# Edge-count build regrouped: nine edge tiles per scatter group, with a new row and chunk shape for the key tiles and a separate step for the source-class histogram

A Trainium2 kernel in raw Bass, reviewed for correctness before it was run.

## The reference

~~~python
import numpy as np
import jax
import jax.numpy as jnp
def _softmax(x, axis=-1):
    return jax.nn.softmax(x, axis=axis)
def _gelu(x):
    return jax.nn.gelu(x, approximate=True)
def _silu(x):
    return jax.nn.silu(x)
def _sigmoid(x):
    return jax.nn.sigmoid(x)
def _layernorm(x, axis=-1, eps=1e-05):
    m = jnp.mean(x, axis=axis, keepdims=True)
    v = jnp.var(x, axis=axis, keepdims=True)
    return (x - m) / jnp.sqrt(v + eps)
def _scatter_add(tgt, idx, src, axis=0):
    return tgt.at[idx].add(src)
def _segment_sum(src, seg, n):
    return jax.ops.segment_sum(src, seg, n)
kernel_name = 'mk_gnn_preln_d4_gnn_r8_6a350a'
def setup_inputs(seed: int=0):
    np.random.seed(seed)
    _w = jnp.asarray
    def _rec_inputs():
        import jax
        import jax.numpy as jnp
        _gk = jax.random.key(seed)
        x = -0.000202 + 1 * jax.random.normal(jax.random.fold_in(_gk, 1), (6250, 128), jnp.float32)
        src = jax.random.randint(jax.random.fold_in(_gk, 2), (100000,), 0, 6250, jnp.int32)
        dst = jnp.minimum((6250 * jax.random.uniform(jax.random.fold_in(_gk, 3), (100000,)) ** 2.0).astype(jnp.int32), 49999)
        _o = jnp.argsort(dst, stable=True)
        src = src[_o]
        dst = dst[_o]
        return (x, src, dst)
    x, src, dst = _rec_inputs()
    def _L0_gnn_setup():
        import jax, jax.numpy as jnp
        import numpy as np
        N = 6250
        E = 100000
        D = 128
        L = 3
        BN_EPS = 1e-05
        def _bn(h, gamma, beta, mean, var):
            return (h - mean) * (gamma * jax.lax.rsqrt(var + BN_EPS)) + beta
        key = jax.random.key(seed)
        ks = jax.random.split(key, 8)
        x = jax.random.normal(ks[0], (N, D), dtype=jnp.float32)
        edge_index = jax.random.randint(ks[1], (2, E), 0, N, dtype=jnp.int32)
        s = 1.0 / np.sqrt(D)
        W1 = jax.random.uniform(ks[2], (L, D, D), jnp.float32, -s, s)
        b1 = jax.random.uniform(ks[3], (L, D), jnp.float32, -s, s)
        W2 = jax.random.uniform(ks[4], (L, D, D), jnp.float32, -s, s)
        b2 = jax.random.uniform(ks[5], (L, D), jnp.float32, -s, s)
        g = jnp.ones((L, 2, D), jnp.float32)
        be = jnp.zeros((L, 2, D), jnp.float32)
        rm = jax.random.normal(ks[6], (L, 2, D), dtype=jnp.float32) * 0.1
        rv = jax.random.uniform(ks[7], (L, 2, D), jnp.float32, 0.5, 1.5)
        return {'x': x, 'edge_index': edge_index, 'W1': W1, 'b1': b1, 'W2': W2, 'b2': b2, 'g': g, 'be': be, 'rm': rm, 'rv': rv}
    _L0_gnn_all = _L0_gnn_setup()
    _L0_gnn_in = {k: v for k, v in _L0_gnn_all.items() if k in ('W1', 'b1', 'W2', 'b2', 'g', 'be', 'rm', 'rv')}
    del _L0_gnn_all
    def _L1_gnn_setup():
        import jax, jax.numpy as jnp
        import numpy as np
        N_NODES = 6250
        N_EDGES = 100000
        DIM = 128
        BN_EPS = 1e-05
        key = jax.random.key(seed)
        ks = jax.random.split(key, 12)
        d = DIM
        s = 1.0 / np.sqrt(d)
        x = jax.random.normal(ks[0], (N_NODES, d), dtype=jnp.float32)
        edge_index = jax.random.randint(ks[1], (2, N_EDGES), 0, N_NODES, dtype=jnp.int64)
        W_msg = jax.random.uniform(ks[2], (d, d), jnp.float32, -s, s)
        b_msg = jax.random.uniform(ks[3], (d,), jnp.float32, -s, s)
        sa = 1.0 / np.sqrt(2 * d)
        W_att = jax.random.uniform(ks[4], (2 * d, 1), jnp.float32, -sa, sa)
        b_att = jax.random.uniform(ks[5], (1,), jnp.float32, -sa, sa)
        W_ih = jax.random.uniform(ks[6], (3 * d, d), jnp.float32, -s, s)
        b_ih = jax.random.uniform(ks[7], (3 * d,), jnp.float32, -s, s)
        W_hh = jax.random.uniform(ks[8], (3 * d, d), jnp.float32, -s, s)
        b_hh = jax.random.uniform(ks[9], (3 * d,), jnp.float32, -s, s)
        gamma = jnp.ones((d,), jnp.float32)
        beta = jnp.zeros((d,), jnp.float32)
        return {'x': x, 'edge_index': edge_index, 'W_msg': W_msg, 'b_msg': b_msg, 'W_att': W_att, 'b_att': b_att, 'W_ih': W_ih, 'b_ih': b_ih, 'W_hh': W_hh, 'b_hh': b_hh, 'gamma': gamma, 'beta': beta}
    _L1_gnn_all = _L1_gnn_setup()
    _L1_gnn_in = {k: v for k, v in _L1_gnn_all.items() if k in ('W_msg', 'b_msg', 'W_att', 'b_att', 'W_ih', 'b_ih', 'W_hh', 'b_hh', 'gamma', 'beta')}
    del _L1_gnn_all
    def _L2_gnn_setup():
        import jax, jax.numpy as jnp
        import numpy as np
        N, E, F, H, L = (6250, 75000, 128, 128, 5)
        key = jax.random.key(seed)
        ks = jax.random.split(key, 16)
        s = 1.0 / np.sqrt(H)
        u = lambda k, shape: jax.random.uniform(k, shape, jnp.float32, -s, s)
        return {'x': jax.random.normal(ks[0], (N, F), jnp.float32), 'edge_index': jax.random.randint(ks[1], (2, E), 0, N, jnp.int64), 'enc_w1': u(ks[2], (H, F)), 'enc_b1': u(ks[3], (H,)), 'enc_w2': u(ks[4], (H, H)), 'enc_b2': u(ks[5], (H,)), 'conv_w': u(ks[6], (L, H, H)), 'gru_wih': u(ks[7], (3 * H, H)), 'gru_whh': u(ks[8], (3 * H, H)), 'gru_bih': u(ks[9], (3 * H,)), 'gru_bhh': u(ks[10], (3 * H,)), 'dec_w1': u(ks[11], (H, H)), 'dec_b1': u(ks[12], (H,)), 'dec_w2': u(ks[13], (F, H)), 'dec_b2': u(ks[14], (F,))}
    _L2_gnn_all = _L2_gnn_setup()
    _L2_gnn_in = {k: v for k, v in _L2_gnn_all.items() if k in ('enc_w1', 'enc_b1', 'enc_w2', 'enc_b2', 'conv_w', 'gru_wih', 'gru_whh', 'gru_bih', 'gru_bhh', 'dec_w1', 'dec_b1', 'dec_w2', 'dec_b2')}
    del _L2_gnn_all
    def _L3_gnn_setup():
        import jax, jax.numpy as jnp
        import numpy as np
        N_NODES = 6250
        N_EDGES = 100000
        D_IN = 128
        D_OUT = 128
        key = jax.random.key(seed)
        k1, k2, k3, k4 = jax.random.split(key, 4)
        node_features = jax.random.normal(k1, (N_NODES, D_IN), dtype=jnp.float32)
        edge_index = jax.random.randint(k2, (2, N_EDGES), 0, N_NODES, dtype=jnp.int64)
        W = jax.random.normal(k3, (D_OUT, D_IN), dtype=jnp.float32) / np.sqrt(D_IN)
        b = jax.random.normal(k4, (D_OUT,), dtype=jnp.float32) * 0.01
        return {'node_features': node_features, 'edge_index': edge_index, 'W': W, 'b': b}
    _L3_gnn_all = _L3_gnn_setup()
    _L3_gnn_in = {k: v for k, v in _L3_gnn_all.items() if k in ('W', 'b')}
    del _L3_gnn_all
    return {'x': x, 'src': src, 'dst': dst, 'L0_gnn_W1': _L0_gnn_in['W1'], 'L0_gnn_b1': _L0_gnn_in['b1'], 'L0_gnn_W2': _L0_gnn_in['W2'], 'L0_gnn_b2': _L0_gnn_in['b2'], 'L0_gnn_g': _L0_gnn_in['g'], 'L0_gnn_be': _L0_gnn_in['be'], 'L0_gnn_rm': _L0_gnn_in['rm'], 'L0_gnn_rv': _L0_gnn_in['rv'], 'L1_gnn_W_msg': _L1_gnn_in['W_msg'], 'L1_gnn_b_msg': _L1_gnn_in['b_msg'], 'L1_gnn_W_att': _L1_gnn_in['W_att'], 'L1_gnn_b_att': _L1_gnn_in['b_att'], 'L1_gnn_W_ih': _L1_gnn_in['W_ih'], 'L1_gnn_b_ih': _L1_gnn_in['b_ih'], 'L1_gnn_W_hh': _L1_gnn_in['W_hh'], 'L1_gnn_b_hh': _L1_gnn_in['b_hh'], 'L1_gnn_gamma': _L1_gnn_in['gamma'], 'L1_gnn_beta': _L1_gnn_in['beta'], 'L2_gnn_enc_w1': _L2_gnn_in['enc_w1'], 'L2_gnn_enc_b1': _L2_gnn_in['enc_b1'], 'L2_gnn_enc_w2': _L2_gnn_in['enc_w2'], 'L2_gnn_enc_b2': _L2_gnn_in['enc_b2'], 'L2_gnn_conv_w': _L2_gnn_in['conv_w'], 'L2_gnn_gru_wih': _L2_gnn_in['gru_wih'], 'L2_gnn_gru_whh': _L2_gnn_in['gru_whh'], 'L2_gnn_gru_bih': _L2_gnn_in['gru_bih'], 'L2_gnn_gru_bhh': _L2_gnn_in['gru_bhh'], 'L2_gnn_dec_w1': _L2_gnn_in['dec_w1'], 'L2_gnn_dec_b1': _L2_gnn_in['dec_b1'], 'L2_gnn_dec_w2': _L2_gnn_in['dec_w2'], 'L2_gnn_dec_b2': _L2_gnn_in['dec_b2'], 'L3_gnn_W': _L3_gnn_in['W'], 'L3_gnn_b': _L3_gnn_in['b']}
def reference(x, src, dst, L0_gnn_W1, L0_gnn_b1, L0_gnn_W2, L0_gnn_b2, L0_gnn_g, L0_gnn_be, L0_gnn_rm, L0_gnn_rv, L1_gnn_W_msg, L1_gnn_b_msg, L1_gnn_W_att, L1_gnn_b_att, L1_gnn_W_ih, L1_gnn_b_ih, L1_gnn_W_hh, L1_gnn_b_hh, L1_gnn_gamma, L1_gnn_beta, L2_gnn_enc_w1, L2_gnn_enc_b1, L2_gnn_enc_w2, L2_gnn_enc_b2, L2_gnn_conv_w, L2_gnn_gru_wih, L2_gnn_gru_whh, L2_gnn_gru_bih, L2_gnn_gru_bhh, L2_gnn_dec_w1, L2_gnn_dec_b1, L2_gnn_dec_w2, L2_gnn_dec_b2, L3_gnn_W, L3_gnn_b):
    import jax
    import jax.numpy as jnp
    def _L0_gnn_ref(x, edge_index, W1, b1, W2, b2, g, be, rm, rv):
        import jax, jax.numpy as jnp
        import numpy as np
        N = 6250
        E = 100000
        D = 128
        L = 3
        BN_EPS = 1e-05
        def _bn(h, gamma, beta, mean, var):
            return (h - mean) * (gamma * jax.lax.rsqrt(var + BN_EPS)) + beta
        src, dst = (edge_index[0], edge_index[1])
        h = x
        for i in range(L):
            agg = jax.ops.segment_sum(h[src], dst, num_segments=N)
            h = h + agg
            h = jnp.maximum(_bn(h @ W1[i] + b1[i], g[i, 0], be[i, 0], rm[i, 0], rv[i, 0]), 0.0)
            h = h @ W2[i] + b2[i]
            h = jnp.maximum(_bn(h, g[i, 1], be[i, 1], rm[i, 1], rv[i, 1]), 0.0)
        return h
    def _L1_gnn_ref(x, edge_index, W_msg, b_msg, W_att, b_att, W_ih, b_ih, W_hh, b_hh, gamma, beta):
        import jax, jax.numpy as jnp
        import numpy as np
        N_NODES = 6250
        N_EDGES = 100000
        DIM = 128
        BN_EPS = 1e-05
        num_nodes, d = x.shape
        src = edge_index[0]
        dst = edge_index[1]
        xs = x[src]
        xd = x[dst]
        att = jax.nn.sigmoid(xs @ W_att[:d] + xd @ W_att[d:] + b_att)
        messages = (xs @ W_msg + b_msg) * att
        aggregated = jax.ops.segment_sum(messages, dst, num_segments=num_nodes)
        gi = aggregated @ W_ih.T + b_ih
        gh = x @ W_hh.T + b_hh
        i_r, i_z, i_n = jnp.split(gi, 3, axis=1)
        h_r, h_z, h_n = jnp.split(gh, 3, axis=1)
        r = jax.nn.sigmoid(i_r + h_r)
        z = jax.nn.sigmoid(i_z + h_z)
        n = jnp.tanh(i_n + r * h_n)
        h_new = (1.0 - z) * n + z * x
        mean = jnp.mean(h_new, axis=0)
        var = jnp.var(h_new, axis=0)
        return gamma * (h_new - mean) * jax.lax.rsqrt(var + BN_EPS) + beta
    def _L2_gnn_ref(x, edge_index, enc_w1, enc_b1, enc_w2, enc_b2, conv_w, gru_wih, gru_whh, gru_bih, gru_bhh, dec_w1, dec_b1, dec_w2, dec_b2):
        import jax, jax.numpy as jnp
        import numpy as np
        N, E, F, H, L = (6250, 75000, 128, 128, 5)
        src, dst = (edge_index[0], edge_index[1])
        n_nodes = x.shape[0]
        h = jnp.maximum(x @ enc_w1.T + enc_b1, 0.0) @ enc_w2.T + enc_b2
        def step(h, w):
            m = h @ w
            agg = jax.ops.segment_sum(m[src], dst, num_segments=n_nodes)
            gi = agg @ gru_wih.T + gru_bih
            gh = h @ gru_whh.T + gru_bhh
            ir, iz, i_n = jnp.split(gi, 3, axis=1)
            hr, hz, h_n = jnp.split(gh, 3, axis=1)
            r = jax.nn.sigmoid(ir + hr)
            z = jax.nn.sigmoid(iz + hz)
            n = jnp.tanh(i_n + r * h_n)
            return ((1.0 - z) * n + z * h, None)
        h, _ = jax.lax.scan(step, h, conv_w)
        h = jnp.maximum(h, 0.0)
        out = jnp.maximum(h @ dec_w1.T + dec_b1, 0.0) @ dec_w2.T + dec_b2
        return jax.nn.sigmoid(out)
    def _L3_gnn_ref(node_features, edge_index, W, b):
        import jax, jax.numpy as jnp
        import numpy as np
        N_NODES = 6250
        N_EDGES = 100000
        D_IN = 128
        D_OUT = 128
        source_nodes = edge_index[0]
        dest_nodes = edge_index[1]
        neighbor_features = node_features[source_nodes]
        aggregated = jax.ops.segment_sum(neighbor_features, dest_nodes, num_segments=node_features.shape[0])
        return aggregated @ W.T + b
    edge_index = jnp.stack([src, dst])
    h = jnp.maximum(_layernorm(x, axis=-1), 0.0)
    x = x + _L0_gnn_ref(h, edge_index, L0_gnn_W1, L0_gnn_b1, L0_gnn_W2, L0_gnn_b2, L0_gnn_g, L0_gnn_be, L0_gnn_rm, L0_gnn_rv)
    h = jnp.maximum(_layernorm(x, axis=-1), 0.0)
    x = x + _L1_gnn_ref(h, edge_index, L1_gnn_W_msg, L1_gnn_b_msg, L1_gnn_W_att, L1_gnn_b_att, L1_gnn_W_ih, L1_gnn_b_ih, L1_gnn_W_hh, L1_gnn_b_hh, L1_gnn_gamma, L1_gnn_beta)
    h = jnp.maximum(_layernorm(x, axis=-1), 0.0)
    x = x + _L2_gnn_ref(h, edge_index, L2_gnn_enc_w1, L2_gnn_enc_b1, L2_gnn_enc_w2, L2_gnn_enc_b2, L2_gnn_conv_w, L2_gnn_gru_wih, L2_gnn_gru_whh, L2_gnn_gru_bih, L2_gnn_gru_bhh, L2_gnn_dec_w1, L2_gnn_dec_b1, L2_gnn_dec_w2, L2_gnn_dec_b2)
    h = jnp.maximum(_layernorm(x, axis=-1), 0.0)
    x = x + _L3_gnn_ref(h, edge_index, L3_gnn_W, L3_gnn_b)
    return x
_drawn_inputs = setup_inputs
def setup_inputs(seed=0):
    import zlib
    import numpy as np
    out = dict(_drawn_inputs(seed))
    spreads = {'L0_gnn_g': (1.0, 0.2),
     'L0_gnn_be': (0.0, 0.1),
     'L1_gnn_gamma': (1.0, 0.6),
     'L1_gnn_beta': (0.0, 0.8)}
    factors = {'L0_gnn_b1': 5.004,
     'L1_gnn_b_msg': 5.509,
     'L1_gnn_W_att': 28.048,
     'L1_gnn_b_ih': 27.179,
     'L1_gnn_W_hh': 4.71,
     'L1_gnn_b_hh': 58.421,
     'L2_gnn_enc_w1': 107.101,
     'L2_gnn_enc_b1': 106.507,
     'L2_gnn_enc_w2': 29.574,
     'L2_gnn_enc_b2': 200.0,
     'L2_gnn_conv_w': 100.074,
     'L2_gnn_gru_wih': 77.832,
     'L2_gnn_gru_whh': 200.0,
     'L2_gnn_gru_bih': 200.0,
     'L2_gnn_gru_bhh': 200.0,
     'L2_gnn_dec_w1': 29.646,
     'L2_gnn_dec_b1': 200.0,
     'L2_gnn_dec_w2': 8.0,
     'L2_gnn_dec_b2': 200.0,
     'L3_gnn_b': 199.904}
    for name, (base, spread) in spreads.items():
        noise = np.random.default_rng([zlib.crc32(name.encode()), seed]).standard_normal(out[name].shape)
        drawn = base * np.exp(spread * noise) if base else spread * noise
        out[name] = jnp.asarray(drawn.astype(out[name].dtype))
    for name, factor in factors.items():
        out[name] = (out[name] * factor).astype(out[name].dtype)
    return out
~~~

## The kernel before

This version passed the check below.

Parts that the change does not touch are left out, as marked.

~~~python
from contextlib import ExitStack, contextmanager
import numpy as np
import concourse.bass as bass
from concourse import mybir
F32 = mybir.dt.float32
BF16 = mybir.dt.bfloat16
F16 = mybir.dt.float16
F32R = mybir.dt.float32r
I32 = mybir.dt.int32
U32 = mybir.dt.uint32
ALU = mybir.AluOpType
ACT = mybir.ActivationFunctionType
N = 6250
E = 100000
D = 128
P = 128
NB = -(-N // P)
NP = NB * P
SLAB_BLOCKS = 7
NSLAB = NB // SLAB_BLOCKS
SLAB = SLAB_BLOCKS * P
CW = 448
NCH = NP // CW
HC = NCH // 2
HALF = HC * CW
SLOTS = 7
LN_EPS = 1e-5
HIGH_BITS = -(1 << 12)
WIDENERS = {"scalar": (0, 0, 3), "vector": (1, 3, 3), "gpsimd": (2, 6, 1)}
assert NB % SLAB_BLOCKS == 0 and NP % CW == 0 and NCH % 2 == 0 and SLAB == 2 * CW and NB % SLOTS == 0
PARTS = [(0, 4), (4, 3)]
SRC_SHIFT = 13
PITCH = 1 << SRC_SHIFT
KEY_BASE = 0x20000000
KEY_MASK = KEY_BASE - 1
GROUP = 8
TROWS = 112
TCH = 7
NT = TROWS * TCH
NG = NT // GROUP
GW = GROUP * P
FULL_T, TAIL = divmod(E, P)
assert NT * P >= E and NP <= PITCH and NG % 2 == 0
FIRST_MARK = 2048
EXACT = 2048
MOST = 61440
PLANES = 3
PLANE_ROWS = NP + 1
FILL_DMAS = 2 * NB + 1
PAD_TARGET = 1024
class Semaphores(dict):
    credited = frozenset()
@contextmanager
def stage(nc, *names, credited=()):
    s = Semaphores((n, nc.alloc_semaphore(f"{n}_{nc.next_id()}")) for n in (*names, *credited))
    s.credited = frozenset(credited)
    for name in credited:
        nc.gpsimd.sem_inc(s[name])
    if credited:
        nc.all_engine_barrier()
    with nc.Block() as block:
        yield block, s
    nc.clear_and_free_semaphores(list(s.values()))
    nc.all_engine_barrier()
def pairs(*names):
    return [f"{n}{u}" for n in names for u in (0, 1)]
def wait(engine, s, name, value):
    engine.wait_ge(s[name], value + (name in s.credited))
    if not isinstance(value, int):
        engine.sem_inc(s["passed"])
def scratch(nc, ctx, name, shape, dt=F32):
    return ctx.enter_context(nc.sbuf_tensor(f"{name}_{nc.next_id()}", shape, dt))
class Chain:
    def __init__(self, engine, sem):
        self.engine, self.sem, self.n = engine, sem, 0
    def add(self, instruction):
        instruction.then_inc(self.sem, 1)
        self.n += 1
        return instruction
    def sync(self):
        self.engine.wait_ge(self.sem, self.n)
    def restart(self):
        self.sync()
        self.engine.sem_clear(self.sem)
        self.n = 0
def build_counts(nc, src, dst, count, more, many):
    keyrow = nc.dram_tensor("keyrow", [NT * P], F32, kind="Internal").ap()
    with ExitStack() as ctx:
        def sb(name, shape, dt):
            return ctx.enter_context(nc.sbuf_tensor(name, shape, dt))
        ident = sb("b_ident", [P, P], F32)
        s_rows = sb("s_rows", [TROWS, TCH, P], I32)
        d_rows = sb("d_rows", [TROWS, TCH, P], I32)
        key_rows = sb("key_rows", [TROWS, TCH, P], I32)
        keyT = sb("keyT", [P, NT], F32)
        low_rows = sb("low_rows", [TROWS, TCH * P], I32)
        classes = sb("classes", [TROWS, TCH * P], BF16)
        ones = sb("ones", [TROWS, TCH * P], BF16)
        ones_sq = sb("ones_sq", [TROWS, P], F32)
        class_i = sb("class_i", [P, P], I32)
        class_no = sb("class_no", [P, P], F32)
        part_hist = sb("part_hist", [TROWS, P], F32)
        largest = sb("largest", [P, 1], F32)
        zeros = sb("zeros", [P, NP], F16)
        order_i = sb("order_i", [P, GROUP, GW], I32)
        weight = sb("weight", [P, GROUP, GW], F32)
        dump_i = sb("dump_i", [P, GROUP], I32)
        dump = sb("dump", [P, GROUP], I32)
        rows = [sb(f"rows{b}", [P, GW], F32) for b in (0, 1)]
        junk = sb("junk", [P, GROUP, GW], BF16)
        acc = sb("acc", [P, GROUP], F32)
        repeated = sb("repeated", [P, GROUP], U32)
        where = sb("where", [P, GROUP], I32)
        index = [sb(f"index{b}", [P, GROUP], U32) for b in (0, 1)]
        amount = [sb(f"amount{b}", [P, GROUP], F16) for b in (0, 1)]
        amount_f32 = [sb(f"amount_f32_{b}", [P, GROUP], F32) for b in (0, 1)]
        ps = ctx.enter_context(nc.psum_tensor("b_ps", [P, 2, 512], F32))
        before_copies = []
        with stage(nc, "pad", "edges", "id0", "id1", "ord", "dve", "keys", "tr", "kout") as (block, s):
            whole = (TCH - 1) * TROWS
            @block.gpsimd
            def _(e):
                e.memset(ident[:, :], 0.0).then_inc(s["id0"], 1)
                wait(e, s, "id0", 1)
                e.affine_select(out=ident[:, :], in_=ident[:, :], compare_op=ALU.not_equal, fill=1.0, base=0,
                                pattern=[[-1, P]], channel_multiplier=1).then_inc(s["id1"], 1)
                e.iota(order_i[:, :, :], pattern=[[P, GROUP], [-1, GW]], base=0, channel_multiplier=1)\
                    .then_inc(s["ord"], 1)
                e.iota(dump_i[:, :], pattern=[[P, GROUP]], base=NP << SRC_SHIFT, channel_multiplier=1)\
                    .then_inc(s["ord"], 1)
                e.iota(class_i[:, :], pattern=[[1, P]], base=0, channel_multiplier=0).then_inc(s["ord"], 1)
            @block.sync
            def _(e):
                for n, (edges, tile) in enumerate(((src, s_rows), (dst, d_rows))):
                    e.dma_start(tile[:, 0:TCH - 1, :], edges[0:whole * P].rearrange("(c p l) -> p c l", p=TROWS, l=P))\
                        .then_inc(s["edges"], 16)
                    wait(e, s, "pad", 2 * n + 2)
                    e.dma_start(tile[0:FULL_T - whole, TCH - 1, :],
                                edges[whole * P:FULL_T * P].rearrange("(p l) -> p l", l=P)).then_inc(s["edges"], 16)
                    e.dma_start(tile[FULL_T - whole:FULL_T - whole + 1, TCH - 1, 0:TAIL],
                                edges[FULL_T * P:E].rearrange("(a l) -> a l", a=1)).then_inc(s["edges"], 16)
                wait(e, s, "keys", 1)
                e.dma_start(keyrow.rearrange("(c p l) -> p c l", p=TROWS, l=P), key_rows[:, :, :].bitcast(F32))\
                    .then_inc(s["kout"], 16)
                wait(e, s, "kout", 16)
            @block.vector
            def _(e):
                ch = Chain(e, s["dve"])
                for tile, value in ((s_rows, NP), (d_rows, PAD_TARGET)):
                    e.memset(tile[:, TCH - 1, :], value).then_inc(s["pad"], 2)
                ch.add(e.memset(zeros[:, :], 0.0))
                ch.add(e.memset(ones[:, :], 1.0))
                ch.add(e.memset(ones_sq[:, :], 1.0))
                wait(e, s, "ord", 3)
                ch.add(e.tensor_copy(class_no[:, :], class_i[:, :]))
                ch.add(e.tensor_scalar(weight[:, :, :], order_i[:, :, :], 0.0, float(FIRST_MARK), ALU.is_gt, ALU.mult))
                ch.add(e.tensor_scalar(dump[:, :], dump_i[:, :], KEY_BASE, None, ALU.bitwise_or))
                ch.sync()
                ch.add(e.tensor_scalar(weight[:, :, :], weight[:, :, :], 1.0, None, ALU.add))
                wait(e, s, "edges", 6 * 16)
                ch.add(e.tensor_scalar(key_rows[:, :, :], s_rows[:, :, :], SRC_SHIFT, KEY_BASE,
                                       ALU.logical_shift_left, ALU.bitwise_or))
                ch.add(e.tensor_scalar(low_rows[:, :], s_rows[:, :, :].rearrange("p c l -> p (c l)"), P - 1, None,
                                       ALU.bitwise_and))
                ch.sync()
                ch.add(e.tensor_copy(classes[:, :], low_rows[:, :]))
                before_copies.append(ch.n)
                e.tensor_tensor(key_rows[:, :, :], key_rows[:, :, :], d_rows[:, :, :], ALU.bitwise_or)\
                    .then_inc(s["keys"], 1)
                for c in range(TCH):
                    wait(e, s, "tr", c + 1)
                    ch.add(e.tensor_copy(keyT[:, c * TROWS:(c + 1) * TROWS], ps[:, c % 2, 0:TROWS]))
                ch.sync()
            @block.tensor
            def _(e):
                wait(e, s, "keys", 1)
                wait(e, s, "id1", 1)
                for c in range(TCH):
                    if c >= 2:
                        wait(e, s, "dve", before_copies[0] + c - 1)
                    e.transpose(ps[:, c % 2, 0:TROWS], key_rows[:, c, :].bitcast(F32), ident[0:TROWS, 0:TROWS])\
                        .then_inc(s["tr"], 1)
        def scatter(counts, fill, amount, histogram=None):
            with stage(nc, "zero", "dve", "hist", "total", "landed", "passed", *pairs("load", "made"),
                       credited=pairs("used", "freed")) as (block, s):
                @block.sync
                def _(e):
                    fill(e, s["zero"])
                    with e.Fori(0, NG // 2) as i:
                        for b in (0, 1):
                            wait(e, s, f"used{b}", i)
                            e.dma_start(rows[b][:, :], keyrow[bass.ds(i * (2 * GW) + b * GW, GW)]
                                        .rearrange("(a l) -> a l", a=1).to_broadcast([P, GW]))\
                                .then_inc(s[f"load{b}"], 16)
                    wait(e, s, "used0", NG // 2)
                    wait(e, s, "used1", NG // 2)
                @block.vector
                def _(e):
                    ch = Chain(e, s["dve"])
                    if histogram is not None:
                        histogram(ch, s)
                    with e.Fori(0, NG // 2) as i:
                        for b in (0, 1):
                            wait(e, s, f"load{b}", i * 16 + 16)
                            col = i * (2 * GROUP) + b * GROUP
                            for t in range(GROUP):
                                ch.add(e.scalar_tensor_tensor(
                                    junk[:, t, :], rows[b][:, :], keyT[:, bass.ds(col + t, 1)],
                                    weight[:, t, :], ALU.is_equal, ALU.mult, accum_out=acc[:, t:t + 1]))
                            ch.add(e.tensor_copy(where[:, :], keyT[:, bass.ds(col, GROUP)].bitcast(I32)))
                            ch.sync()
                            e.sem_inc(s[f"used{b}"])
                            ch.add(e.tensor_scalar(repeated[:, :], acc[:, :], FIRST_MARK - 0.5, None, ALU.is_gt))
                            ch.sync()
                            ch.add(e.copy_predicated(where[:, :], repeated[:, :], dump[:, :]))
                            ch.sync()
                            wait(e, s, f"freed{b}", i)
                            ch.add(e.scalar_tensor_tensor(amount[b][:, :], acc[:, :], FIRST_MARK - 0.5, acc[:, :],
                                                          ALU.is_lt, ALU.mult))
                            ch.add(e.tensor_scalar(index[b][:, :], where[:, :].bitcast(U32), KEY_MASK, None,
                                                   ALU.bitwise_and))
                            ch.sync()
                            e.sem_inc(s[f"made{b}"])
                        ch.restart()
                if histogram is not None:
                    @block.tensor
                    def _(e):
                        wait(e, s, "hist", 1)
                        e.matmul(ps[:, 0, 0:P], ones_sq[:, :], part_hist[:, :], start=True, stop=True)\
                            .then_inc(s["total"], 1)
                @block.gpsimd
                def _(e):
                    e.wait_ge(s["zero"], 16 * FILL_DMAS)
                    with e.Fori(0, NG // 2) as i:
                        for b in (0, 1):
                            wait(e, s, f"made{b}", i + 1)
                            for t in range(GROUP):
                                e.indirect_dma_start(
                                    out=counts, out_offset=bass.IndirectOffsetOnAxis(ap=index[b][:, t:t + 1], axis=0),
                                    in_=amount[b][:, t:t + 1], in_offset=None, compute_op=ALU.add)\
                                    .then_inc(s["landed"], 16)
                            wait(e, s, "landed", i * (2 * GROUP * 16) + (b + 1) * GROUP * 16)
                            e.sem_inc(s[f"freed{b}"])
        def filler(table):
            def fill(e, sem):
                zero = zeros[:, :].bitcast(table.dtype)
                e.dma_start(table[NP:NP + 1, :].rearrange("a (p t) -> (a p) t", p=16), zero[0:16, 0:PITCH // 16])\
                    .then_inc(sem, 16)
                with e.Fori(0, NB) as k:
                    for h in (0, 1):
                        e.dma_start(table[bass.ds(k * P, P), h * HALF:(h + 1) * HALF], zero[:, 0:HALF])\
                            .then_inc(sem, 16)
            return fill
        def find_many(ch, s):
            e = ch.engine
            with e.Fori(0, P // GROUP) as i:
                for t in range(GROUP):
                    ch.add(e.scalar_tensor_tensor(
                        junk[0:TROWS, 0, 0:TCH * P], classes[:, :], class_no[0:TROWS, bass.ds(i * GROUP + t, 1)],
                        ones[:, :], ALU.is_equal, ALU.mult, accum_out=acc[0:TROWS, t:t + 1]))
                    ch.sync()
                ch.add(e.tensor_copy(part_hist[:, bass.ds(i * GROUP, GROUP)], acc[0:TROWS, :]))
                ch.restart()
            e.sem_inc(s["hist"])
            e.wait_ge(s["total"], 1)
            ch.add(e.tensor_reduce(largest[:, :], ps[:, 0, 0:P], mybir.AxisListType.X, ALU.max)); ch.sync()
            ch.add(e.tensor_scalar(many, largest[:, :], EXACT - 0.5, None, ALU.is_gt))
            ch.restart()
        first = count.rearrange("(s t) o -> s (t o)", t=PITCH)
        scatter(count, filler(first), amount, histogram=find_many)
        flag = nc.values_load(many[0:1, 0:1], min_val=0, max_val=1)
        with nc.If(flag > 0):
            exact = nc.dram_tensor("exact", [PLANE_ROWS * PITCH, 1], F32, kind="Internal").ap()
            table = exact.rearrange("(s t) o -> s (t o)", t=PITCH)
            scatter(exact, filler(table), amount_f32)
            wide = [sb(f"wide{u}", [P, HALF // 2], F32) for u in (0, 1)]
            cut = [[sb(f"cut{u}_{p}", [P, HALF // 2], F16) for p in range(PLANES)] for u in (0, 1)]
            with nc.Fori(0, NB) as k:
                with nc.Fori(0, 2) as h:
                    def piece(t, row, u):
                        return t[bass.ds(k * P + row, P), bass.ds(h * HALF + u * (HALF // 2), HALF // 2)]
                    with stage(nc, "dve", "stored", *pairs("load", "cut")) as (block, s):
                        @block.sync
                        def _(e):
                            for u in (0, 1):
                                e.dma_start(wide[u][:, :], piece(table, 0, u)).then_inc(s[f"load{u}"], 16)
                            for u in (0, 1):
                                wait(e, s, f"cut{u}", 1)
                                for p in range(PLANES):
                                    to = piece(first, 0, u) if p == 0 else piece(more, (p - 1) * NP, u)
                                    e.dma_start(to, cut[u][p][:, :])\
                                        .then_inc(s["stored"], 16)
                            wait(e, s, "stored", 2 * PLANES * 16)
                        @block.vector
                        def _(e):
                            ch = Chain(e, s["dve"])
                            for u in (0, 1):
                                w = wide[u][:, :]
                                wait(e, s, f"load{u}", 16)
                                ch.add(e.tensor_scalar(cut[u][0][:, :], w, float(MOST), None, ALU.min)); ch.sync()
                                for p in range(1, PLANES):
                                    ch.add(e.tensor_tensor(w, w, cut[u][p - 1][:, :], ALU.subtract)); ch.sync()
                                    ch.add(e.tensor_copy(cut[u][p][:, :], w)); ch.sync()
                                e.sem_inc(s[f"cut{u}"])
        return flag
class Net:
    def __init__(self, nc, ctx, count, more, many):
        self.nc, self.ctx, self.more, self.many = nc, ctx, more, many
        self.count = count.rearrange("(s t) o -> s (t o)", t=PITCH)
        sb = self.sb
        self.hT = sb("hT", [P, NP])
        self.aggT = sb("aggT", [P, NP])
        self.xN = sb("xN", [P, NP])
        self.hN = sb("hN", [P, NP + HALF])
        self.ring = sb("ring", [P, SLOTS, HALF], F16)
        self.ident = sb("ident", [P, P])
        self.zero = sb("zero", [P, CW], BF16)
        self.eps = sb("eps", [P, 1])
        self.part = [sb(f"part{u}", [P, nb * P]) for u, (_, nb) in enumerate(PARTS)]
        self.ps = ctx.enter_context(nc.psum_tensor("ps", [P, 8, 512], F32))
    def sb(self, name, shape, dt=F32):
        return self.ctx.enter_context(self.nc.sbuf_tensor(name, shape, dt))
    def room(self, n):
        return self.hN[:, n * CW:(n + 1) * CW]
    def setup(self, x, matrices, vectors, directs):
        nc, P_ = self.nc, P
        full = (N // P) * P
        nm = len(matrices)
        self.wT = self.sb("wT", [P, nm, P])
        with ExitStack() as tmp:
            raw = self.ring[:, 0:3, :].rearrange("p s t -> p (s t)").bitcast(F32)[:, 0:nm * P]\
                .rearrange("p (m t) -> p m t", t=P)
            with stage(nc, "id0", "cst", "x0", "x1", "w", "v", "tr", "cp") as (block, s):
                @block.gpsimd
                def _(e):
                    e.memset(self.ident[:, :], 0.0).then_inc(s["id0"], 1)
                    wait(e, s, "id0", 1)
                    e.affine_select(out=self.ident[:, :], in_=self.ident[:, :], compare_op=ALU.not_equal, fill=1.0,
                                    base=0, pattern=[[-1, P]], channel_multiplier=1).then_inc(s["cst"], 1)
                    e.memset(self.zero[:, :], 0.0).then_inc(s["cst"], 1)
                    e.memset(self.eps[:, :], LN_EPS).then_inc(s["cst"], 1)
                    wait(e, s, "cst", 3)
                @block.sync
                def _(e):
                    e.dma_start(self.xN[:, 0:full].rearrange("p (k f) -> p k f", f=D),
                                x[0:full, :].rearrange("(k p) f -> p k f", p=P)).then_inc(s["x1"], 16)
                    for i, m in enumerate(matrices):
                        e.dma_start(raw[:, i, :], m).then_inc(s["w"], 16)
                    wait(e, s, "x0", 1)
                    e.dma_start(self.xN[0:N - full, full:NP], x[full:N, :]).then_inc(s["x1"], 16)
                    with nc.allow_non_contiguous_dma(reason="vectors of 128 words, one to a partition"):
                        for tile, v in vectors:
                            e.dma_start(tile, v).then_inc(s["v"], 16)
                    for tile, v in directs:
                        e.dma_start(tile, v).then_inc(s["v"], 16)
                    wait(e, s, "x1", 32)
                    wait(e, s, "v", 16 * (len(vectors) + len(directs)))
                @block.vector
                def _(e):
                    e.memset(self.xN[:, full:NP], 0.0).then_inc(s["x0"], 1)
                    for i in range(nm):
                        wait(e, s, "tr", i + 1)
                        e.tensor_copy(self.wT[:, i, :], self.ps[:, i % 8, 0:P]).then_inc(s["cp"], 1)
                    wait(e, s, "cp", nm)
                @block.tensor
                def _(e):
                    wait(e, s, "cst", 3)
                    wait(e, s, "w", 16 * nm)
                    for i in range(nm):
                        if i >= 8:
                            wait(e, s, "cp", i - 7)
                        e.transpose(self.ps[:, i % 8, 0:P], raw[:, i, :], self.ident[:, :]).then_inc(s["tr"], 1)
    @staticmethod
    def rsqrt(ch, y, var, root, t):
        e = ch.engine
        ch.add(e.reciprocal(y, root)); ch.sync()
        ch.add(e.tensor_tensor(t, y, y, ALU.mult)); ch.sync()
        ch.add(e.scalar_tensor_tensor(t, var, LN_EPS, t, ALU.add, ALU.mult)); ch.sync()
        ch.add(e.tensor_scalar(t, t, -0.5, 1.5, ALU.mult, ALU.add)); ch.sync()
        ch.add(e.tensor_tensor(y, y, t, ALU.mult)); ch.sync()
    def norm(self, add):
        nc, ps = self.nc, self.ps
        names = ["passed", "dve", "stats", "root"] + pairs("cut", "normed")
        credited = pairs(*["turned", "added"] * add, "turned_h", "stored")
        with ExitStack() as tmp, stage(nc, *names, credited=credited) as (block, s):
            rest = [scratch(nc, tmp, f"rest{u}", [P, nb * P]) for u, (_, nb) in enumerate(PARTS)]
            stats = [scratch(nc, tmp, f"stats{u}", [P, nb, 6]) for u, (_, nb) in enumerate(PARTS)]
            mv_slab = scratch(nc, tmp, "mv_slab", [P, SLAB_BLOCKS, 2])
            mv = scratch(nc, tmp, "mv", [P, 2 * NB])
            mean, var = (mv[:, :].rearrange("p (k t) -> p k t", t=2)[:, :, n] for n in (0, 1))
            root = scratch(nc, tmp, "root", [P, NB])
            inv = scratch(nc, tmp, "inv", [P, NB])
            tmp1 = scratch(nc, tmp, "tmp1", [P, NB])
            def cols(i, u):
                b0, nb = PARTS[u]
                return bass.ds(i * SLAB + b0 * P, nb * P)
            if add:
                @block.gpsimd
                def _(e):
                    with e.Fori(0, NSLAB) as i:
                        for u in (0, 1):
                            wait(e, s, f"turned{u}", i)
                            e.tensor_copy(self.part[u][:, :], self.hT[:, cols(i, u)]).then_inc(s[f"cut{u}"], 1)
            @block.tensor
            def _(e):
                if add:
                    with e.Fori(0, NSLAB) as i:
                        for u, (_, nb) in enumerate(PARTS):
                            wait(e, s, f"cut{u}", i + 1)
                            wait(e, s, f"added{u}", i)
                            for b in range(nb):
                                ins = e.transpose(ps[:, u, b * P:(b + 1) * P], self.part[u][:, b * P:(b + 1) * P],
                                                  self.ident[:, :])
                            ins.then_inc(s[f"turned{u}"], 1)
                with e.Fori(0, NSLAB) as i:
                    for u, (_, nb) in enumerate(PARTS):
                        wait(e, s, f"normed{u}", i + 1)
                        wait(e, s, f"stored{u}", i)
                        for b in range(nb):
                            ins = e.transpose(ps[:, 2 + u, b * P:(b + 1) * P], rest[u][:, b * P:(b + 1) * P],
                                              self.ident[:, :])
                        ins.then_inc(s[f"turned_h{u}"], 1)
            @block.vector
            def _(e):
                ch = Chain(e, s["dve"])
                with e.Fori(0, NSLAB) as i:
                    if add:
                        for u, (b0, nb) in enumerate(PARTS):
                            wait(e, s, f"turned{u}", i + 1)
                            ch.add(e.tensor_tensor(self.xN[:, cols(i, u)], ps[:, u, 0:nb * P], self.xN[:, cols(i, u)],
                                                   ALU.add))
                        ch.sync()
                        for u in (0, 1):
                            e.sem_inc(s[f"added{u}"])
                    for u, (b0, nb) in enumerate(PARTS):
                        for b in range(nb):
                            ch.add(e.bn_stats(stats[u][:, b, :], self.xN[:, bass.ds(i * SLAB + (b0 + b) * P, P)]))
                    ch.sync()
                    for u, (b0, nb) in enumerate(PARTS):
                        for b in range(nb):
                            ch.add(e.bn_aggr(mv_slab[:, b0 + b, :], stats[u][:, b, :]))
                    ch.sync()
                    ch.add(e.tensor_copy(mv[:, bass.ds(i * (2 * SLAB_BLOCKS), 2 * SLAB_BLOCKS)],
                                         mv_slab[:, :, :].rearrange("p b t -> p (b t)")))
                    ch.restart()
                e.sem_inc(s["stats"])
                e.wait_ge(s["root"], 1)
                self.rsqrt(ch, inv[:, :], var, root[:, :], tmp1[:, :])
                ch.restart()
                with e.Fori(0, NSLAB) as i:
                    for u, (b0, nb) in enumerate(PARTS):
                        wait(e, s, f"turned_h{u}", i)
                        for b in range(nb):
                            k = i * SLAB_BLOCKS + b0 + b
                            ch.add(e.tensor_scalar(rest[u][:, b * P:(b + 1) * P],
                                                   self.xN[:, bass.ds(i * SLAB + (b0 + b) * P, P)],
                                                   mv[:, bass.ds(k * 2, 1)], inv[:, bass.ds(k, 1)],
                                                   ALU.subtract, ALU.mult))
                        ch.sync()
                        e.sem_inc(s[f"normed{u}"])
                    ch.restart()
            @block.scalar
# ... lines 463 to 524 left out
    def sum_over(self, plane, w=None, add_self=False, load=(), prepare_act=None, prepare_dve=None):
# ... lines 526 to 529 left out
        SPARE = 7
# ... lines 531 to 695 left out
    def dense(self, source, layers, target, first_relu=False):
        nc, ps = self.nc, self.ps
        L = len(layers)
# ... lines 699 to 809 left out
    def attend(self, msg, scores, source_scores, gate_room, plane=0):
        nc, ps = self.nc, self.ps
        turns = NB // SLOTS
        R = 3
# ... lines 814 to 880 left out
    def batch_norm(self, gamma, beta):
        nc = self.nc
        W = 250
# ... lines 884 to 957 left out
def program(nc, a, out):
    count = nc.dram_tensor("count", [PLANE_ROWS * PITCH, 1], F16, kind="Internal").ap()
    more = nc.dram_tensor("more", [(PLANES - 1) * NP, PITCH], F16, kind="Internal").ap()
    with nc.sbuf_tensor("many", [P, 1], I32) as many:
        many_flag = build_counts(nc, a["src"], a["dst"], count, more, many[:, :])
    with ExitStack() as ctx:
# ... lines 964 to 1035 left out
        with nc.sbuf_tensor("msg", [P, NP], F32) as msg:
# ... lines 1037 to 1058 left out
def kernel(**inputs):
# ... lines 1060 to 1063 left out
    for name, value in inputs.items():
        value = np.ascontiguousarray(value)
        arrays[f"in_{name}"] = value
        aps[name] = nc.dram_tensor(f"in_{name}", value.shape, mybir.dt.from_np(value.dtype), kind="ExternalInput").ap()
    out = nc.dram_tensor("out", (N, D), F32, kind="ExternalOutput").ap()
# ... lines 1069 to 1072 left out
~~~

## The change

The count-table build handles nine tiles of 128 edges per group instead of eight. Fewer groups then wait for their accumulating scatters to land, and more scatters are in flight at once. The key tiles become 99 rows by 8 chunks, so that the 792 tiles divide into 88 groups, an even number for the double buffer. The histogram of source classes keeps a step of eight, because 128 classes do not divide by nine.

~~~diff
--- before.py
+++ after.py
@@ -32,11 +32,11 @@
 SRC_SHIFT = 13
 PITCH = 1 << SRC_SHIFT
 KEY_BASE = 0x20000000
 KEY_MASK = KEY_BASE - 1
-GROUP = 8
-TROWS = 112
-TCH = 7
+GROUP = 9
+TROWS = 99
+TCH = 8
 NT = TROWS * TCH
 NG = NT // GROUP
 GW = GROUP * P
 FULL_T, TAIL = divmod(E, P)
@@ -252,15 +252,16 @@
                             .then_inc(sem, 16)
             return fill
         def find_many(ch, s):
             e = ch.engine
-            with e.Fori(0, P // GROUP) as i:
-                for t in range(GROUP):
+            at_once = 8
+            with e.Fori(0, P // at_once) as i:
+                for t in range(at_once):
                     ch.add(e.scalar_tensor_tensor(
-                        junk[0:TROWS, 0, 0:TCH * P], classes[:, :], class_no[0:TROWS, bass.ds(i * GROUP + t, 1)],
+                        junk[0:TROWS, 0, 0:TCH * P], classes[:, :], class_no[0:TROWS, bass.ds(i * at_once + t, 1)],
                         ones[:, :], ALU.is_equal, ALU.mult, accum_out=acc[0:TROWS, t:t + 1]))
                     ch.sync()
-                ch.add(e.tensor_copy(part_hist[:, bass.ds(i * GROUP, GROUP)], acc[0:TROWS, :]))
+                ch.add(e.tensor_copy(part_hist[:, bass.ds(i * at_once, at_once)], acc[0:TROWS, 0:at_once]))
                 ch.restart()
             e.sem_inc(s["hist"])
             e.wait_ge(s["total"], 1)
             ch.add(e.tensor_reduce(largest[:, :], ps[:, 0, 0:P], mybir.AxisListType.X, ALU.max)); ch.sync()
~~~

## The check

The check is the build for the chip, then a run in the instruction-level simulator with its race detector on. The run must end, and the outputs must be finite and agree with the reference within bounds. The ways it can end:

A. it passes
B. a data race: two accesses to the same memory (SBUF, PSUM or DRAM) that nothing orders, a PSUM bank conflict among them
C. a semaphore race: a wait that different increments can meet, or an increment or clear that is not ordered with a wait and can change what the wait sees
D. deadlock or hang: instructions wait on each other for ever, whether the build finds the cycle, the simulator stops, or the run times out
E. NaN or inf turns up in an output or on the way
F. wrong values: finite, but they differ from the reference by more than the check allows
G. a read of memory that was never written or still holds another tile's data, or an access out of bounds
H. the build refuses the kernel: no space, an operand or instruction that the hardware rules do not allow, or a check of the builder such as low-precision accumulation
I. the chip stops the program with an error

## The review, before the run

**Shapes.** `NT` = 99·8 = 792, `NG` = 88 and `GW` = 1152. `whole` = 693, so the last chunk holds 88 full rows and a 32-edge tail in row 88 of 99. Both pad memsets precede those DMAs through `wait(e, s, "pad", 2 * n + 2)`. The `keyrow` order (c p l) and the `keyT` columns c·99+p name the same tile. The largest `keyT` column read is 43·18+9+8 = 791. Safe.

**Space.** `order_i` and `weight` grow to 41,472 B each, `junk` to 20,736 B and `rows` to 9,216 B. With the `wide` and `cut` tiles, the build uses about 183 KB per partition, below the roughly 208 KiB usable. Safe.

**PSUM.** The transposes alternate two banks. Chunk c ≥ 2 waits for `before_copies[0] + c - 1`, which covers the copy of chunk c−2. This holds for eight chunks.

**Semaphores.** `landed` rises by 2·9·16 = 288 per trip, and the wait is `i * (2 * GROUP * 16) + (b + 1) * GROUP * 16`. The `load`, `used`, `made` and `freed` counts depend only on trips. `ch.restart()` bounds the chain. Safe.

**Histogram.** `at_once = 8` divides 128, `acc[0:TROWS, 0:at_once]` matches its target, and `junk[0:TROWS, 0, 0:TCH * P]` needs 1024 of 1152 columns. Safe.

**Numerics of the dedupe.** A group's count is at most 1152, below `FIRST_MARK - 0.5` and exact in F16. The marked sum stays near 2.4 million, exact in fp32.

**Scatter targets: least trust.** Nine `indirect_dma_start` calls with `compute_op=ALU.add` go out with no wait among them; only the group's end waits on `landed`. The scheme therefore needs every cell named in one group to be distinct. First occurrences have distinct keys. Repeats go to `dump`, built from `pattern=[[P, GROUP]], base=NP << SRC_SHIFT, channel_multiplier=1`, which is row NP, column 128t+p. With eight tiles those columns were 0..1023, and the pad key sat just past them at `PAD_TARGET = 1024`. With nine they are 0..1151, so the dump cell of (t=8, p=0) is the pad's own cell.

The data reaches this case. There are 101,376 − 100,000 = 1376 pads.
- Group 87 covers 100,224..101,375, all pads. (t=0, p=0) is the first occurrence and adds 1152 to (NP, 1024). (t=8, p=0) is a repeat and adds 0 to the same cell.
- Group 86 covers 99,072..100,223. The first pad is at offset 928 (t=7, p=32), and offset 1024 (t=8, p=0) is again a repeated pad.

In both groups two accumulating DMAs read and write one DRAM cell with no completion wait between them. The Trainium skill's "DMA: Bandwidth & Descriptors" says that DMAs on one queue are not ordered by it and that an accumulate must wait for an earlier access to the same bytes. Row NP lies outside the 49 blocks the fill and cut loops cover, so the values are probably unharmed. The race detector is what would object. The old layout kept even zero-valued dump writes apart per tile and partition, which suggests that exact cells matter.

**Side effect.** Pads have source 6272, which is class 0. That class now totals about 784 + 1376 = 2160, above `EXACT - 0.5`, where it was about 1136 before. The `many` branch therefore almost certainly runs. The second `scatter` repeats the collision in F32, and then the planes are cut. From the code shown this path gives the same counts, but it costs time and was probably not taken before with these inputs.

**What could still let it pass.** The detector might treat same-queue or indirect accumulating DMAs as ordered, or might not resolve their addresses. The old version, with eight such DMAs in flight on one table, cannot settle that.

Chances: A 0.21, B 0.65, C 0.01, D 0.04, E 0.01, F 0.04, G 0.01, H 0.02, I 0.01.

Forecast: B

## The result

The version failed with a data race.

~~~text
RaceCondition: Single-core race (core 0)
READ(count) without proper synchronization with prior op WRITE(count) that updates landed_168 to 12512, but this READ only waited on landed_168 >= 12480 since its last clear or decrement (3 increments before that are not counted). Both are SDMA packets (numbered per (queue, engine) ring, over the whole run, in the order their producers registered them): prior is packet #781 on SWDGE queue 0 (qPoolDynamic) engine 0; current is packet #782 on SWDGE queue 0 (qPoolDynamic) engine 0: same ring (engine 0), but no packet from #781 up to (not including) #782 carries DMB, and a bit on the later packet  [cut]
Prior Instruction I-536 :  PL DMACopy out=[dt.float16@count_set:[[1, 51388416], [1, 1]]] in=[dt.float16@amount0_set+7:[[9, 128], [1, 1]], dt.uint32@index0_set+7:[[9, 128], [1, 1]], R[Pool_last_index_534]] queue=qPoolDynamic mode=Copy oob_is_err=True cce_op=AluOpType.add single_packet=False ant_dge_precooked=False  update:S[landed_168]+=16
Current Instruction I-539 :  PL DMACopy out=[dt.float16@count_set:[[1, 51388416], [1, 1]]] in=[dt.float16@amount0_set+8:[[9, 128], [1, 1]], dt.uint32@index0_set+8:[[9, 128], [1, 1]], R[Pool_last_index_537]] queue=qPoolDynamic mode=Copy oob_is_err=True cce_op=AluOpType.add single_packet=False ant_dge_precooked=False  update:S[landed_168]+=16
~~~

## The repair

A later version passed the same check. Against the failing version:

~~~diff
--- before.py
+++ after.py
@@ -41,19 +41,19 @@
 GW = GROUP * P
 FULL_T, TAIL = divmod(E, P)
 assert NT * P >= E and NP <= PITCH and NG % 2 == 0
 FIRST_MARK = 2048
 EXACT = 2048
 MOST = 61440
 PLANES = 3
 PLANE_ROWS = NP + 1
 FILL_DMAS = 2 * NB + 1
-PAD_TARGET = 1024
+PAD_TARGET = GW
 class Semaphores(dict):
     credited = frozenset()
 @contextmanager
 def stage(nc, *names, credited=()):
     s = Semaphores((n, nc.alloc_semaphore(f"{n}_{nc.next_id()}")) for n in (*names, *credited))
     s.credited = frozenset(credited)
     for name in credited:
         nc.gpsimd.sem_inc(s[name])
     if credited:
~~~

## Why

The fault is a constant that did not follow `GROUP`. The dump cells for repeated keys come from `e.iota(dump_i[:, :], pattern=[[P, GROUP]], base=NP << SRC_SHIFT, channel_multiplier=1)`, which is row NP, column 128t+p. With `GROUP = 8` those columns were 0..1023. The padding edges have source NP and destination `PAD_TARGET = 1024`, the first free column after them. With `GROUP = 9` the dump columns become 0..1151, so tile t=8, lane p=0 dumps into column 1024, the padding key's own cell.

The arithmetic meets the message, apart from the 12480 discussed below:
- `landed` is not credited and gains 16 per scatter, so 12512 is 782·16, the 782nd scatter. Since 782 = 86·9 + 8, it is t=7 of group 86, which is trip i=43 with b=0. The tool prints `amount0_set+7` for it, and `amount0_set+8` for the current one, t=8 of the same group.
- Group 86 starts at edge 86·1152 = 99,072, so t=7 starts at 99,968. Real edges end at 100,000, hence lane p=32 of t=7 is the group's first pad. It keeps its own key and adds 224, the number of pads in the group, to (NP, 1024).
- Lane p=0 of t=8 is a repeated pad. `copy_predicated` sends it to dump column 128·8 + 0 = 1024 with amount 0.

Both scatters use `compute_op=ALU.add`, so the second reads the cell the first writes. The loop over `t` issues the nine scatters with no wait between them. The only wait on `landed` is `wait(e, s, "landed", i * (2 * GROUP * 16) + (b + 1) * GROUP * 16)`, after the group. The tool adds that the two packets share one ring but that no packet from the first up to the second carries DMB, so the ring does not order them.

Group 87 holds only pads and has the same collision between t=0 and t=8, but group 86 comes first. Earlier groups hold no pads, so there this cell can be named only as the dump cell of t=8, p=0, at most once in a group.

The repair is one line, `PAD_TARGET = GW`. `GW` is 9·128 = 1152, just past the last dump column 1151 and well inside `PITCH` of 8192. First occurrences have distinct keys, repeats have distinct dump cells, and the two sets no longer meet. This is a cure: no cell is named twice in a group, and the existing `landed` wait separates groups. Tying the constant to `GW` also keeps it just past the dump columns if `GROUP` changes again. The repaired version passed the same check. It leaves the 99-by-8 shape and the `at_once` histogram step as they were, so neither causes the race.

Not settled: how the tool arrives at 12480. The code's `landed` waits are multiples of 144, and 12480 is not one. The last such wait before group 86 is 12384. The runs also do not show whether the `many` branch is taken. The failure is in the first scatter, the one into `count`.

## On a chip

The race is real on a chip: the skill page "DMA: Bandwidth & Descriptors" says an accumulating DMA holds nothing between its read and its write, so the later add of 0 could write back an old value and lose the 224. In the code shown the cell lies in row NP, which the plane-cutting loop never reads, so the damage would probably stay in a discard cell. The lines that consume `count` are left out, and no chip run is shown.

## The review in hindsight

The review was right in letter and cause. The deciding step was to demand that "every cell named in one group to be distinct" and then to list both sources of cells in numbers: dump columns 0..1151 against `PAD_TARGET = 1024`. It then checked that the data reaches the case, and its group 86 entry, first pad at t=7, p=32 and a repeated pad at t=8, p=0, is the pair the tool reported.

It listed group 87 before group 86, although group 86 runs first. That changes nothing in the conclusion.

Its remaining doubt, whether the detector resolves the addresses of indirect scatters, could not be closed from the code. The run closed it: the detector does follow them and does not take the shared queue as an order between these two accumulates. The claim that the `many` branch "almost certainly runs" rests on the expected class total of about 2160, and no run shown confirms it.

## What to carry to other kernels

When a group size or tile count changes, look for literal constants that were chosen to sit just outside a range derived from it, such as a padding key next to a block of dump cells, and recompute both ranges. For accumulating scatters in flight together, list every cell each can name, including padding and discard cells with an amount of zero, and require them to be disjoint between scatters and distinct within each one. Sharing a queue or ring does not by itself order two accumulates on the same cell; a wait for the full increment of the first one's completion semaphore, before the second is issued, does.
